# A change to a kernel

A Trainium2 kernel in Tile for eight cores. Each change is traced through the code before it is run; then its result is given, and at the end why.

## The inputs

From the reference program:

~~~python
kernel_name = 'mk_recurrent_d1_jaxref_r4_7fabcd'
_drawn_inputs = setup_float32
def setup_float32(seed: int=0):
    np.random.seed(seed)
    _w = jnp.asarray
    def _L0_attn_setup():
        import jax, jax.numpy as jnp
        import numpy as np
        B, S, D = (4, 512, 256)
        SCALE = 1.0 / np.sqrt(D)
        key = jax.random.key(0)
        k1, k2, k3 = jax.random.split(key, 3)
        x = jax.random.normal(k1, (B, S, D), dtype=jnp.float32)
        bound = 1.0 / np.sqrt(D)
        W_qk = jax.random.uniform(k2, (D, D), minval=-bound, maxval=bound, dtype=jnp.float32)
        W_v = jax.random.uniform(k3, (D, D), minval=-bound, maxval=bound, dtype=jnp.float32)
        alibi_slope = jnp.full((1,), 0.5, dtype=jnp.float32)
        return {'x': x, 'W_qk': W_qk, 'W_v': W_v, 'alibi_slope': alibi_slope}
    _L0_attn_in = _L0_attn_setup()
    def _L0_ffn_setup():
        import math
        import jax, jax.numpy as jnp
        import numpy as np
        B, S, D, F, E = (8, 512, 256, 1024, 8)
        CAPACITY_FACTOR = 1.0
        key = jax.random.key(0)
        k1, k2, k3, k4 = jax.random.split(key, 4)
        x = jax.random.normal(k1, (B, S, D), dtype=jnp.float32)
        Wr = jax.random.normal(k2, (D, E), dtype=jnp.float32) * (1.0 / math.sqrt(D))
        W1 = jax.random.normal(k3, (E, D, F), dtype=jnp.float32) * (1.0 / math.sqrt(D))
        W2 = jax.random.normal(k4, (E, F, D), dtype=jnp.float32) * (1.0 / math.sqrt(F))
        return {'x': x, 'Wr': Wr, 'W1': W1, 'W2': W2}
    _L0_ffn_in = _L0_ffn_setup()
    _d = {'L0_attn_x': _L0_attn_in['x'], 'L0_attn_W_qk': _L0_attn_in['W_qk'], 'L0_attn_W_v': _L0_attn_in['W_v'], 'L0_attn_alibi_slope': _L0_attn_in['alibi_slope'], 'L0_ffn_Wr': _L0_ffn_in['Wr'], 'L0_ffn_W1': _L0_ffn_in['W1'], 'L0_ffn_W2': _L0_ffn_in['W2']}
    _x0 = _d['L0_attn_x']
    _d['L0_attn_x'] = jax.random.normal(jax.random.fold_in(jax.random.key(0), 1), (2, 2048, 256), dtype=_x0.dtype)
    del _x0
    return _d
def setup_float32(seed=0):
    import zlib
    import numpy as np
    out = dict(_drawn_inputs(seed))
    spreads = {}
    factors = {'L0_attn_W_qk': 3.262}
    for name, (base, spread) in spreads.items():
        noise = np.random.default_rng([zlib.crc32(name.encode()), seed]).standard_normal(out[name].shape)
        drawn = base * np.exp(spread * noise) if base else spread * noise
        out[name] = jnp.asarray(drawn.astype(out[name].dtype))
    for name, factor in factors.items():
        out[name] = (out[name] * factor).astype(out[name].dtype)
    return out
def setup_inputs():
    return {k: jnp.asarray(v).astype(jnp.bfloat16) for k, v in setup_float32(0).items()}
~~~

## The kernel

This version passes the check below. Parts that the changes do not touch are left out, as marked.

~~~python
import numpy as np
import concourse.bass as bass
from concourse import mybir
from concourse.libnrt import PhysicalAddress
from concourse.replica_groups import logical_to_physical_core_id, get_dma_mask_from_physical
BF = mybir.dt.bfloat16
F32 = mybir.dt.float32
I32 = mybir.dt.int32
ALU = mybir.AluOpType
ACT = mybir.ActivationFunctionType
AX = mybir.AxisListType
ENG = mybir.EngineType
D = 256
F = 1024
E = 8
CAP = 512
EPS = 1e-5
PHASES = (0, 1, 3, 2)
BANKS = {'b': 3, 't': 2, 'm': 2}
DIRECT = (2, 3)
def input_shard_spec():
    ax = ("core_a", "core_b", "hbm")
    return {"L0_ffn_W1": (ax, None, None), "L0_ffn_W2": (ax, None, None)}
def _percore():
    t = np.zeros((8, 36), np.float32)
    for c in range(8):
        t[c, 0] = c - 8
        t[c, 1] = -128 * (c % 4)
        t[c, 2] = c // 4
        t[c, 3:7] = [16 * (c // 4) + 4 * j + c % 4 for j in range(4)]
        t[c, 8:12] = [128 * ((c + s) % 4) for s in range(4)]
        for s in range(1, 4):
            t[c, 12 + 8 * (s - 1) + 4 * (c // 4) + (c + s) % 4] = 1.0
    return t
ORDER = """
13v 9t 15v 44g 11t 17v 10s 43g 19v 39g 12v 20v 18v 14v k2 21t 16v 129v 22s 25v 23s 40g 45s 26v 24v 27v 79v k2 124t 28v 29g 77v 78s 31g 42g 76v 41s 46v
k2 80t 94v 126g 81s 47v 95v 125s 48v 49v 103g 117v k3 50t 105s 51t 52v 82t 104v 118g 54v 53s 112s 55v 106t 119g 56t 83v 107s 57t 58v 96v 97g 108t 98s
60v 86t 59v 110g 109s 61v 72v 120t 64v 87s 84t 62g 68v 121s 65v 122t 69v 73v 85v 123s 101t 111g 102v 99t 66g 242t 127v 100s 128v 88v 115t 130v 243v
190t 116s 70g 113t 142v 131t 191v 143s 240t 74g 114v 144t 246t 132v 145v 263s 241v 146t 247v 133t 148t 192v 147v 166s 203t 149s 167v 244t 178v 193s
204v 168t 150t 179v 169s 245v 154s 134v 180t 155v 170t 151s 181v 135v 152g 248v 156t 139v 138v 172t 171s 136v 157v 137v 140v 89v 249s 182t 141v 173v
160t 194v 183v 174t 161v 90s 158t 250v 91v 175s 92v 184t 93v 176g 159s 195v 251v 205t 185s 162t 206v 207v 186t 208s 163v 164g 196t 187s 220t 209v 197v
188g 210v 222t 221v 224t 223v 211t 256t 225v 212s 198t 199t 257v 258t 200s 226v 213t 259v 227s 264g 201t 214v 252t 202v 254t 215t 275g 255v 253s 216t
228v 229v 286g 234t 217s 232t 235v 218t 266s 267v 260t 233v 219s 298g 268v 269v 230t 277s 278v 261t 231s 279v 288s 280v 236t 262s 289v 290t 300s 238v
237t 291v 301v 292v 239s 302t 303v 304v
"""
class _Plan:
    def __init__(self):
        self.ops, self.writer, self.readers = [], {}, {}
    def __call__(self, engs, fn, r="", w="", dur=0.0, pre=0.0, lat=0.0, ps=None, bias=0.0):
        if isinstance(engs, str):
            engs = {engs: dur}
        r, w = r.split(), w.split()
        i = len(self.ops)
        deps = sorted({p for k in r for p in self.writer[k]})
        self.ops.append(dict(i=i, engs=engs, fn=fn, deps=deps, pre=pre, lat=lat, ps=ps, bias=bias, r=r, w=w))
        for k in r:
            self.readers.setdefault(k, []).append(i)
        for k in w:
            self.writer.setdefault(k, []).append(i)
            if k in ("rxq", "stq"):
                self.writer[k] = [i]
        return i
def kernel(tc, ins, outs):
    nc = tc.nc
    x, out = ins["L0_attn_x"], outs[0]
    xf = x[:, :, :].rearrange("b s d -> (b s) d")
    of = out[:, :, :].rearrange("b s d -> (b s) d")
    pid = nc.sync.partition_id()
    pcore = nc.inline_tensor(_percore(), name="pcore_tab")
    with (
        tc.sbuf_pool(name="sb", bufs=1) as sb,
        tc.tile_pool(name="dr", bufs=1, space=bass.MemoryType.DRAM) as dr,
        tc.psum_pool(name="pb", bufs=BANKS["b"]) as pb,
        tc.psum_pool(name="pt", bufs=BANKS["t"]) as pt,
        tc.psum_pool(name="pm", bufs=BANKS["m"]) as pm,
        tc.psum_pool(name="pw", bufs=1) as pw,
    ):
        V, S, G, T = nc.vector, nc.scalar, nc.gpsimd, nc.tensor
        eng_of = {"v": V, "s": S, "g": G, "t": T}
        tiles = {}
        def new(name, shape, dtype=F32):
            tiles[name] = sb.tile(shape, dtype, name=name)
            return tiles[name]
        def bank(tag, name, shape, dtype=F32):
            tiles[name] = {"b": pb, "t": pt, "m": pm}[tag].tile(shape, dtype, name=name, tag=tag)
            return tiles[name]
        st_own, em_own = new("st_own", [128, 8]), new("em_own", [128, 4])
        st_all, em_all = new("st_all", [128, 8, 8]), new("em_all", [128, 8, 4])
        fin = [new(f"fin{j}", [128, 8, D], BF) for j in range(4)]
        gbuf = dr.tile([4, 8, 128, D], BF, name="gbuf")
        def iota(t, pattern, mul):
            G.iota(t[:], pattern=pattern, base=0, channel_multiplier=mul, allow_small_or_imprecise_dtypes=True)
        pmi = new("pmi", [128, 128])
        iota(pmi, [[1, 128]], -1)
# ... lines 95 to 100 left out
        ) as cc:
            sem_e, sem_s, sem_g, sem_f = cc.sems[0], cc.sems[1], cc.sems[2:6], cc.sems[6:10]
            with tc.manual_schedule(engines={ENG.PE, ENG.Activation, ENG.DVE, ENG.Pool}):
# ... lines 104 to 117 left out
                def load_keys(h, s):
                    return nc.sync.dma_start(out=xk[h][s - 1][:], in_=xv[bass.ds(bsel, 1), bass.ds((pid + s) % 4, 1), :, 2 * h:2 * h + 2].rearrange("b k p j d -> (b k p) j d"))
                wqk = new("wqk", [128, 2, D], BF)
                nc.sync.dma_start(out=wqk[:], in_=ins["L0_attn_W_qk"][:, :].rearrange("(a p) e -> p a e", p=128))
# ... lines 122 to 134 left out
                wp = pw.tile([128, 512], F32, name="wp")
                def keep_clock(n):
                    for _ in range(n):
                        T.matmul(wp[:], lhsT=warm[:, 0:128], rhs=warm[:], start=True, stop=True)
# ... lines 139 to 171 left out
                def centered(dst_ps, w, blk):
                    for a in range(2):
                        T.matmul(dst_ps, lhsT=(cent if a == blk else negj)[:], rhs=w[:, a, :], start=(a == 0), stop=(a == 1))
# ... lines 175 to 187 left out
                op = _Plan()
                def released(key, at):
                    op("x" + key, None, w=key, dur=0.0, pre=0.0, lat=at)
                for k, at in (("xo0", 3.65), ("xo1", 4.05), ("pc", 4.25), ("wqk", 5.05), ("xk01", 5.4), ("xk02", 5.8), ("xk03", 6.2), ("wv", 6.6), ("xk11", 7.0)):
                    released(k, at)
                def affine(e, out_, in_, scale, bias_):
                    if e == "s":
                        S.activation(out=out_, in_=in_, func=ACT.Identity, scale=scale, bias=bias_)
                    else:
                        eng_of[e].tensor_scalar(out=out_, in0=in_, scalar1=scale, scalar2=bias_, op0=ALU.mult, op1=ALU.add)
                def copy(e, out_, in_):
                    if e == "s":
                        S.copy(out_, in_)
                    else:
                        eng_of[e].tensor_copy(out_, in_)
                def evac(src, dst, r, w, shape_view, engs):
                    op(engs, lambda e: copy(e, shape_view(dst), tiles[src][:]), r=r, w=w)
                def transposes(name, src, n, r):
                    def fn(e):
                        ps = bank("t", name, [128, n, 128], BF)
                        for t in range(n):
                            T.transpose(ps[:, t, :], src(t), ident[:])
                    op("t", fn, r=r, w=name, dur=(0.107 if name.startswith("xops") else 0.066) * n, ps=("t", name))
                EV = {"v": 0.33, "s": 0.48}
                xoT = [new(f"xoT{h}", [128, 2, 2, 128], BF) for h in range(2)]
                mvo = new("mvo", [128, 4, 2])
                def stats(t):
                    st = new(f"st{t}", [128, 6])
                    def a(e):
                        V.bn_stats(out=st[:], in_=xown[t])
                    def b(e):
                        V.bn_aggr(out=mvo[:, t, :], in_=st[:])
                    op("v", a, r=f"xo{t // 2}", w=f"st{t}", dur=0.34)
                    op("v", b, r=f"st{t}", w="mvo", dur=0.07)
# ... lines 222 to 226 left out
                def logits(e):
                    lg = bank("m", "lg", [128, 4, E])
                    for j in range(4):
                        for i in range(4):
                            T.matmul(lg[:, j, :], lhsT=xoT[j // 2][:, i // 2, j % 2, :], rhs=(wrh, wrl)[i % 2][:, i // 2, :], start=(i == 0), stop=(i == 3))
# ... lines 232 to 242 left out
                def score_expert(e):
                    state["gate"] = V.tensor_tensor(out=cand[:], in0=ceq[:], in1=iota8[:].unsqueeze(1).broadcast_to([128, 4, E]), op=ALU.mult)
                op("v", score_expert, r="ceq", w="cand", dur=0.1)
                state = {}
                def argmax(e):
                    state["em"] = V.tensor_reduce(out=em_own[:], in_=cand[:], axis=AX.X, op=ALU.min)
                op("v", argmax, r="cand", w="em", dur=0.1)
                def share(e, all_, own, sem):
                    inc = cc.remote_dma_broadcast_einops(all_[:], own[:], remote_sem=sem, repeat="R p f -> S p R f")
                    cc.wait_inc(sem, inc, acquire=[all_[:]])
                def share_experts(e):
                    share(e, em_all, em_own, sem_e)
                    def after(dma):
                        tc.add_manual_dep(dma.ins, state["gate"].ins.name, mybir.DependencyInfo(mybir.DependencyClass.Sync, mybir.DependencyReason.DATA), reason="load behind the exchange")
                    for s in (2, 3):
                        after(load_keys(1, s))
                    for h in range(2):
                        after(nc.sync.dma_start(out=w1[h][:], in_=w1s[h]))
                    after(nc.sync.dma_start(out=w2[:], in_=ins["L0_ffn_W2"][0, :, :].rearrange("(a p) d -> p a d", p=128)))
# ... lines 262 to 279 left out
                BIG = 2.0 ** 100
                op("g", lambda e: G.tensor_scalar(out=npb[:], in0=pc[:, 1:2], scalar1=BIG, scalar2=None, op0=ALU.mult), r="pc", w="npb", dur=0.17)
                def penalty(e):
                    if e == "s":
                        S.activation(out=pen[:], in_=rel[:], func=ACT.Relu, scale=BIG, bias=npb[:])
                    else:
                        V.tensor_scalar(out=pen[:], in0=rel[:], scalar1=npc[:], scalar2=BIG, op0=ALU.is_gt, op1=ALU.mult)
                op({"v": 0.4, "s": 0.71}, penalty, r="npc npb rel", w="pen")
                op("v", lambda e: V.scalar_tensor_tensor(out=bias[0][:], in0=rel[:], scalar=slope[:], in1=pen[:], op0=ALU.mult, op1=ALU.subtract), r="pen rel", w="bias0", dur=0.6)
                em_v = em_all[:].rearrange("p (b k) j -> p b j k", b=2)
                dm = new("dm", [128, 32], BF)
                op("v", lambda e: V.tensor_scalar(out=m33[:, 1:33].rearrange("p (b j k) -> p b j k", b=2, j=4), in0=em_v, scalar1=pc[:, 0:1], scalar2=None, op0=ALU.is_equal), r="ex pc", w="m", dur=0.15)
                op("v", lambda e: V.tensor_tensor_scan(out=sc[:, 1:33], data0=ones32[:, 0:32], data1=m33[:, 1:33], initial=0.0, op0=ALU.mult, op1=ALU.add), r="m", w="sc", dur=0.12)
                op("v", lambda e: V.tensor_tensor(out=dm[:], in0=m33[:, 1:33], in1=m33[:, 0:32], op=ALU.subtract), r="m", w="dm", dur=0.09)
                def first_slot(e):
                    T.matmul(bank("b", "bps", [32, 1])[:], lhsT=sc[:, 0:32], rhs=ones[:], start=True, stop=True)
                def column_table(e):
                    ct = bank("b", "ct", [32, 129])
                    T.matmul(ct[:, 128:129], lhsT=m33[:, 0:32], rhs=ones[:], start=True, stop=True)
                    T.matmul(ct[:, 0:128], lhsT=dm[:], rhs=tri[:], start=True, stop=True)
                op("t", first_slot, r="sc", w="bps", dur=0.04, ps=("b", "bps"))
                op("t", column_table, r="m dm", w="ct", dur=0.12, ps=("b", "ct"))
                bnd = new("bnd", [32, 1])
                op("v", lambda e: V.tensor_copy(bnd[:], tiles["bps"][:]), r="bps", w="bnd", dur=0.07)
                op({"s": 0.16, "v": 0.14}, lambda e: copy(e, tab[:, 0:129], tiles["ct"][:]), r="ct", w="tab")
                ge = [new(f"ge{h}", [32, w_], BF) for h, w_ in ((0, 128), (1, 384))]
                for h, sl, d in ((0, slice(0, 128), 0.2), (1, slice(128, 512), 0.33)):
                    op("v", lambda e, h=h, sl=sl: V.tensor_scalar(out=ge[h][:], in0=iotas[:, sl], scalar1=bnd[:, 0:1], scalar2=None, op0=ALU.is_ge), r="bnd", w=f"ge{h}", dur=d)
                dv = {}
                def slots_0(e):
                    dps = bank("b", "dps0", [128, 1, 130])
                    T.matmul(dps[:, 0, :], lhsT=ge[0][:], rhs=tab[:], start=True, stop=True)
                def slots_1(e):
                    dps = bank("b", "dps1", [128, 3, 130])
                    for t in range(3):
                        T.matmul(dps[:, t, :], lhsT=ge[1][:, t * 128:(t + 1) * 128], rhs=tab[:], start=True, stop=True)
                op("t", slots_0, r="ge0 tab", w="dps0", dur=0.12, ps=("b", "dps0"))
                op("t", slots_1, r="ge1 tab", w="dps1", dur=0.3, ps=("b", "dps1"))
                idx = [new(f"idx{t}", [128, 1], I32) for t in range(4)]
                xe = [new(f"xe{t}", [128, D], BF) for t in range(4)]
# ... lines 320 to 322 left out
                for t in range(4):
                    h, i = min(t, 1), max(t - 1, 0)
                    cnt, junk = new(f"cnt{t}", [128, 1]), new(f"junk{t}", [128, 127], BF)
                    op("v", lambda e, h=h, i=i, cnt=cnt, junk=junk: V.tensor_scalar(out=junk[:], in0=tiles[f"dps{h}"][:, i, 0:127], scalar1=th[h][:, i:i + 1], scalar2=0.0, op0=ALU.is_le, op1=ALU.add, accum_out=cnt[:]), r=f"th{h} dps{h}", w=f"cnt{t}", dur=0.26)
                    op("v", lambda e, h=h, i=i, t=t, cnt=cnt: V.scalar_tensor_tensor(out=idx[t][:], in0=tiles[f"dps{h}"][:, i, 129:130], scalar=128.0, in1=cnt[:], op0=ALU.mult, op1=ALU.add), r=f"cnt{t} dps{h}", w=f"idx{t}", dur=0.07)
                    op("g", lambda e, t=t: G.indirect_dma_start(out=xe[t][:], out_offset=None, in_=xf, in_offset=bass.IndirectOffsetOnAxis(ap=idx[t][:], axis=0)), r=f"idx{t}" + (f" xeq{t - 1}" if t else ""), w=f"xeq{t}", dur=0.96)
                    op("d", None, r=f"xeq{t}", w=f"xe{t}", pre=0.5, dur=0.19, lat=0.75)
                NO = {"v": 0.26, "s": 0.49, "g": 0.53}
                xno = new("xno", [128, 4, D], BF)
# ... lines 332 to 335 left out
                for a in range(2):
                    transposes(f"xnops{a}", lambda t, a=a: xno[:, t, a * 128:(a + 1) * 128], 4, "xno")
                    op(EV, lambda e, a=a: copy(e, xnoT[a][:], tiles[f"xnops{a}"][:]), r=f"xnops{a}", w=f"xnoT{a}")
                def query(a):
                    def fn(e):
                        ps = bank("b", f"qps{a}", [128, 512])
                        for kk in range(2):
                            T.matmul(ps[:], lhsT=wqk[:, kk, a * 128:(a + 1) * 128], rhs=xnoT[kk][:].rearrange("p t q -> p (t q)"), start=(kk == 0), stop=(kk == 1))
                    return fn
                for a in range(2):
                    op("t", query(a), r="xnoT0 xnoT1 wqk", w=f"qps{a}", dur=0.5, ps=("b", f"qps{a}"))
                    op({"s": 0.48, "v": 0.6}, lambda e, a=a: S.mul(qT[a][:], tiles[f"qps{a}"][:], 1.0 / 16.0) if e == "s" else V.tensor_scalar(out=qT[a][:], in0=tiles[f"qps{a}"][:], scalar1=1.0 / 16.0, scalar2=None, op0=ALU.mult), r=f"qps{a}", w=f"qT{a}")
                lsh = [new(f"lsh{i}", [128, 4, E]) for i in range(3)]
                hp = new("hp", [128, 4])
                hsum, hinv = new("hsum", [128, 4]), new("hinv", [128, 4])
                op("v", lambda e: V.tensor_tensor(out=lsh[0][:], in0=tiles["lg"][:], in1=lmx[:].unsqueeze(2).broadcast_to([128, 4, E]), op=ALU.subtract), r="lg lmx", w="lsh0", dur=0.1)
                op("v", lambda e: V.tensor_tensor(out=lsh[1][:], in0=lsh[0][:], in1=rso.unsqueeze(2).broadcast_to([128, 4, E]), op=ALU.mult), r="lsh0 rso", w="lsh1", dur=0.1)
                op("s", lambda e: S.activation(out=lsh[2][:], in_=lsh[1][:], func=ACT.Exp), r="lsh1", w="lsh2", dur=0.12)
                op("v", lambda e: V.tensor_reduce(out=hsum[:], in_=lsh[2][:], axis=AX.X, op=ALU.add), r="lsh2", w="hsum", dur=0.1)
                op("v", lambda e: V.reciprocal(out=hinv[:], in_=hsum[:]), r="hsum", w="hinv", dur=0.09)
                op("v", lambda e: V.scalar_tensor_tensor(out=hp[:], in0=hinv[:], scalar=0.5, in1=rso, op0=ALU.mult, op1=ALU.mult), r="hinv rso", w="hp", dur=0.07)
                stm, sst = new("stm", [128, 3, 8, 8]), new("sst", [128, 3, 8])
                op("v", lambda e: V.tensor_tensor(out=stm[:], in0=st_all[:].rearrange("p r v -> p v r").unsqueeze(1).broadcast_to([128, 3, 8, 8]), in1=pc[:, 12:36].rearrange("p (s r) -> p s r", s=3).unsqueeze(2).broadcast_to([128, 3, 8, 8]), op=ALU.mult), r="exs pc", w="stm", dur=0.27)
                op("v", lambda e: V.tensor_reduce(out=sst[:], in_=stm[:], axis=AX.X, op=ALU.add), r="stm", w="sst", dur=0.27)
                xn = [new(f"xn{c}", [128, 3, D], BF) for c in range(4)]
                xnT = [[new(f"xnT{c}{a}", [128, 3, 128], BF) for a in range(2)] for c in range(4)]
                for c in range(4):
                    for k in range(3):
                        op(NO, lambda e, c=c, k=k: affine(e, xn[c][:, k, :], xk[c // 2][k][:, c % 2, :], sst[:, k, c:c + 1], sst[:, k, 4 + c:5 + c]), r=f"sst xk{c // 2}{k + 1}", w=f"xn{c}")
                    for a in range(2):
                        nm = f"xnps{c}{a}"
                        transposes(nm, lambda k, a=a, c=c: xn[c][:, k, a * 128:(a + 1) * 128], 3, f"xn{c}")
                        op({"v": 0.27, "s": 0.37}, lambda e, a=a, c=c, nm=nm: copy(e, xnT[c][a][:], tiles[nm][:]), r=nm, w=f"xnT{c}")
                wvT = new("wvT", [128, 2, D], BF)
                transposes("wvps", lambda i: wv[:, i % 2, (i // 2) * 128:(i // 2 + 1) * 128], 4, "wv")
                op(EV, lambda e: copy(e, wvT[:].rearrange("p a (b q) -> p (a b) q", b=2), tiles["wvps"][:]), r="wvps", w="wvT")
                emf, oh, oho = new("emf", [128, 32]), new("oh", [128, E, 32], BF), new("oho", [128, 4, E], BF)
                op({"v": 0.09, "g": 0.25}, lambda e: eng_of[e].tensor_copy(emf[:].rearrange("p (b j k) -> p b j k", b=2, j=4), em_v), r="ex", w="emf")
                op({"v": 0.34}, lambda e: V.tensor_tensor(out=oh[:], in0=emf[:].unsqueeze(1).broadcast_to([128, E, 32]), in1=iota8[:].unsqueeze(2).broadcast_to([128, E, 32]), op=ALU.is_equal), r="emf", w="oh")
                op({"v": 0.1}, lambda e: V.tensor_tensor(out=oho[:], in0=em_own[:].unsqueeze(2).broadcast_to([128, 4, E]), in1=iota8[:].unsqueeze(1).broadcast_to([128, 4, E]), op=ALU.is_equal), r="em", w="oho")
                before, e128 = new("before", [32, 4]), new("e128", [128, 4])
                op({"v": 0.13}, lambda e: V.tensor_scalar(out=before[:], in0=pc[0:32, 3:7], scalar1=iota32[:], scalar2=None, op0=ALU.is_gt), r="pc", w="before")
                op({"v": 0.07}, lambda e: V.tensor_scalar(out=e128[:], in0=em_own[:], scalar1=128.0, scalar2=1024.0, op0=ALU.mult, op1=ALU.add), r="em", w="e128")
                def column_counts(e):
                    cps = bank("m", "cps", [32, E])
                    for q in range(E):
                        T.matmul(cps[:, q:q + 1], lhsT=oh[:, q, :], rhs=ones[:], start=True, stop=True)
                op("t", column_counts, r="oh", w="cps", dur=0.25, ps=("m", "cps"))
                ccol = new("ccol", [32, 4, E], BF)
                op({"v": 0.1}, lambda e: V.tensor_tensor(out=ccol[:], in0=tiles["cps"][:].unsqueeze(1).broadcast_to([32, 4, E]), in1=before[:].unsqueeze(2).broadcast_to([32, 4, E]), op=ALU.mult), r="cps before", w="ccol")
                def ranks(e):
                    rk = bank("m", "rk", [128, 4, E])
                    flat = rk[:].rearrange("p j e -> p (j e)")
                    T.matmul(flat, lhsT=strict[:], rhs=oho[:].rearrange("p j e -> p (j e)"), start=True, stop=False)
                    T.matmul(flat, lhsT=ones32[0:32, :], rhs=ccol[:].rearrange("p j e -> p (j e)"), start=False, stop=True)
                op("t", ranks, r="oho ccol", w="rk", dur=0.12, ps=("m", "rk"))
                rnb = new("rnb", [128, 4])
                rsel, rown, big, rnk, cidx = new("rsel", [128, 4, E]), new("rown", [128, 4]), new("big", [128, 4]), new("rnk", [128, 4]), new("cidx", [128, 4], I32)
                op("v", lambda e: V.tensor_tensor(out=rsel[:], in0=tiles["rk"][:], in1=oho[:], op=ALU.mult), r="rk oho", w="rsel", dur=0.1)
                op("v", lambda e: V.tensor_reduce(out=rown[:], in_=rsel[:], axis=AX.X, op=ALU.add), r="rsel", w="rown", dur=0.1)
                rint, rdiv = new("rint", [128, 4], I32), new("rdiv", [128, 4], I32)
                op("v", lambda e: V.tensor_copy(rint[:], rown[:]), r="rown", w="rint", dur=0.07)
                op("v", lambda e: V.tensor_scalar(out=rdiv[:], in0=rint[:], scalar1=384, scalar2=None, op0=ALU.bitwise_and), r="rint", w="rdiv", dur=0.07)
                op("v", lambda e: V.tensor_scalar(out=big[:], in0=rown[:], scalar1=float(CAP), scalar2=65536.0, op0=ALU.is_ge, op1=ALU.mult), r="rown", w="big", dur=0.07)
                op("v", lambda e: V.tensor_tensor(out=rnk[:], in0=rown[:], in1=e128[:], op=ALU.add), r="rown e128", w="rnk", dur=0.07)
                op("v", lambda e: V.tensor_tensor(out=rnb[:], in0=rnk[:], in1=big[:], op=ALU.add), r="rnk big", w="rnb", dur=0.07)
                op("v", lambda e: V.scalar_tensor_tensor(out=cidx[:], in0=rdiv[:], scalar=7.0, in1=rnb[:], op0=ALU.mult, op1=ALU.add), r="rdiv rnb", w="cidx", dur=0.07)
                gs = [new(f"gs{t}", [128, D], BF) for t in range(4)]
                xeT = [new(f"xeT{t}", [128, 2, 128], BF) for t in range(4)]
                hT = [[new(f"hT{t}{h}", [128, 4, 128], BF) for h in range(2)] for t in range(4)]
                def up(t, h):
                    def fn(e):
                        ps = bank("b", f"hps{t}{h}", [128, 4, 128])
                        for fb in range(4):
                            for a in range(2):
                                T.matmul(ps[:, fb, :], lhsT=w1[h][:, a, fb * 128:(fb + 1) * 128], rhs=xeT[t][:, a, :], start=(a == 0), stop=(a == 1))
                    return fn
                def relu(t, h):
                    def fn(e):
                        if e == "s":
                            S.activation(out=hT[t][h][:], in_=tiles[f"hps{t}{h}"][:], func=ACT.Relu)
                        else:
                            V.tensor_scalar(out=hT[t][h][:], in0=tiles[f"hps{t}{h}"][:], scalar1=0.0, scalar2=None, op0=ALU.max)
                    return fn
                def down(t):
                    def fn(e):
                        ps = bank("m", f"yps{t}", [128, D])
                        for fb in range(8):
                            T.matmul(ps[:], lhsT=hT[t][fb // 4][:, fb % 4, :], rhs=w2[:, fb, :], start=(fb == 0), stop=(fb == 7))
                    return fn
                def send(t):
                    def fn(e):
                        inc = cc.remote_dma_broadcast_einops(gbuf[t], gs[t][:], remote_sem=sem_g[t], repeat="R p f -> S R p f")
                        state[f"sent{t}"] = inc
                    return fn
                for t in range(4):
                    nmu, xec = new(f"nmu{t}", [128, 1]), new(f"xec{t}", [128, D], BF)
                    def mean(e, t=t, nmu=nmu, xec=xec):
                        if e == "s":
                            S.activation(out=xec[:], in_=xe[t][:], func=ACT.Copy, scale=-1.0 / 256.0, accum_out=nmu[:])
                        else:
                            eng_of[e].tensor_scalar(out=xec[:], in0=xe[t][:], scalar1=-1.0 / 256.0, scalar2=0.0, op0=ALU.mult, op1=ALU.add, accum_out=nmu[:])
                    def center(e, t=t, nmu=nmu, xec=xec):
                        if e == "s":
                            S.activation(out=xec[:], in_=xe[t][:], func=ACT.Identity, bias=nmu[:])
                        else:
                            eng_of[e].tensor_scalar(out=xec[:], in0=xe[t][:], scalar1=nmu[:], scalar2=None, op0=ALU.add)
                    op({"s": 0.4, "v": 0.2}, mean, r=f"xe{t}", w=f"nmu{t}")
                    op({"s": 0.4, "v": 0.2, "g": 0.9}, center, r=f"nmu{t} xe{t}", w=f"xec{t}")
                    transposes(f"xeps{t}", lambda a, xec=xec: xec[:, a * 128:(a + 1) * 128], 2, f"xec{t}")
                    op({"v": 0.2, "s": 0.35}, lambda e, t=t: copy(e, xeT[t][:], tiles[f"xeps{t}"][:]), r=f"xeps{t}", w=f"xeT{t}")
                    for h in range(2):
                        op("t", up(t, h), r=f"xeT{t} w1_{h}", w=f"hps{t}{h}", dur=0.53, ps=("b", f"hps{t}{h}"))
                        op({"s": 0.48, "v": 0.6}, relu(t, h), r=f"hps{t}{h}", w=f"hT{t}{h}")
                    op("t", down(t), r=f"hT{t}0 hT{t}1 w2", w=f"yps{t}", dur=1.05, ps=("m", f"yps{t}"))
                    op({"s": 0.26, "v": 0.34}, lambda e, t=t: copy(e, gs[t][:], tiles[f"yps{t}"][:]), r=f"yps{t}", w=f"gs{t}")
                    op("g", send(t), r=f"gs{t}", w=f"gsq{t}", dur=0.1)
                    op("d", None, r=f"gsq{t}", w=f"gr{t}", pre=0.25, dur=1.46, lat=0.2)
                def attend_out(j):
                    def project(e):
                        oT = state[f"oT{j}"]
                        ps = bank("m", f"spo{j}", [128, D])
                        for a in range(2):
                            T.matmul(ps[:], lhsT=oT[:, a, :], rhs=wvT[:, a, :], start=(a == 0), stop=(a == 1))
                    op("t", project, r=f"oT{j} wvT" + (f" gg{j}" if j in DIRECT else ""), w=f"spo{j}", dur=0.27, ps=("m", f"spo{j}"))
                sn = [new(f"sn{j}", [128, D], BF) for j in range(4)]
                for j in range(4):
                    nch = j + 1
                    sbf = new(f"sbf{j}", [128, nch, 512])
                    mx, nmx, l, rl, rlh = (new(f"{nm}{j}", [128, w_]) for nm, w_ in (("mx", nch), ("nmx", 1), ("l", 1), ("rl", 1), ("rlh", 1)))
                    p = new(f"p{j}", [128, 4 * nch, 128], BF)
                    pT = new(f"pT{j}", [128, 4 * nch, 128], BF)
                    oT = new(f"oT{j}", [128, 2, 128], BF)
                    def score(c, j=j):
                        def fn(e):
                            ps = bank("b", f"sps{j}{c}", [128, 512])
                            for part in range(2):
                                for a in range(2):
                                    rhs = xnT[c][a][:].rearrange("p t q -> p (t q)") if part else xnoT[a][:, c, :]
                                    T.matmul(ps[:, 128:512] if part else ps[:, 0:128], lhsT=qT[a][:, j * 128:(j + 1) * 128], rhs=rhs, start=(a == 0), stop=(a == 1))
                        return fn
                    for c in range(nch):
                        op("t", score(c), r=f"qT0 qT1 xnoT0 xnoT1 xnT{c}", w=f"sps{j}{c}", dur=0.52, ps=("b", f"sps{j}{c}"))
                        op("v", lambda e, c=c, j=j, sbf=sbf, mx=mx: V.tensor_tensor_reduce(out=sbf[:, c, :], in0=tiles[f"sps{j}{c}"][:], in1=bias[j - c][:], scale=1.0, scalar=-3.0e38, op0=ALU.add, op1=ALU.max, accum_out=mx[:, c:c + 1]), r=f"sps{j}{c} bias{j - c}", w=f"sbf{j}", dur=0.61)
                    op("v", lambda e, mx=mx, nmx=nmx: V.tensor_reduce(out=nmx[:], in_=mx[:], axis=AX.X, op=ALU.max, negate=True), r=f"sbf{j}", w=f"nmx{j}", dur=0.07)
                    op("s", lambda e, p=p, sbf=sbf, nmx=nmx, l=l: S.activation(out=p[:].rearrange("p a b -> p (a b)"), in_=sbf[:].rearrange("p a b -> p (a b)"), func=ACT.Exp, bias=nmx[:], accum_out=l[:]), r=f"sbf{j} nmx{j}", w=f"p{j}", dur=0.29 + 0.425 * nch)
                    op("v", lambda e, rl=rl, l=l: V.reciprocal(out=rl[:], in_=l[:]), r=f"p{j}", w=f"rl{j}", dur=0.07)
                    op("v", lambda e, rl=rl, rlh=rlh, j=j: V.tensor_tensor(out=rlh[:], in0=rl[:], in1=hp[:, j:j + 1], op=ALU.mult), r=f"rl{j} hp", w=f"rlh{j}", dur=0.07)
                    for c in range(nch):
                        nm = f"pps{j}{c}"
                        transposes(nm, lambda b, p=p, c=c: p[:, 4 * c + b, :], 4, f"p{j}")
                        op(EV, lambda e, pT=pT, c=c, nm=nm: copy(e, pT[:, 4 * c:4 * c + 4, :], tiles[nm][:]), r=nm, w=f"pT{j}")
                    def values(a, j=j, nch=nch, pT=pT):
                        def fn(e):
                            ps = bank("m", f"ops{j}", [128, 2, 128]) if a == 0 else tiles[f"ops{j}"]
                            for kb in range(4 * nch):
                                key = xn[kb // 4][:, kb % 4 - 1, :] if kb % 4 else xno[:, kb // 4, :]
                                T.matmul(ps[:, a, :], lhsT=key[:, a * 128:(a + 1) * 128], rhs=pT[:, kb, :], start=(kb == 0), stop=(kb == 4 * nch - 1))
                        return fn
                    vr = f"pT{j} xno " + " ".join(f"xn{c}" for c in range(nch))
                    op("t", values(0), r=vr, w=f"opsa{j} ops{j}", dur=0.264 * nch, ps=("m", f"ops{j}"))
                    op("t", values(1), r=vr + f" opsa{j}", w=f"ops{j}", dur=0.264 * nch)
                    if j == PHASES[-1]:
                        for a in range(2):
                            op({"s": 0.16, "v": 0.2}, lambda e, oT=oT, j=j, a=a: copy(e, oT[:, a, :], tiles[f"ops{j}"][:, a, :]), r=f"opsa{j}" if a == 0 else f"ops{j}", w=f"oT{j}")
                    else:
                        op({"s": 0.26, "v": 0.34}, lambda e, oT=oT, j=j: copy(e, oT[:], tiles[f"ops{j}"][:]), r=f"ops{j}", w=f"oT{j}")
                    state[f"oT{j}"] = oT
                    state[f"rlh{j}"] = rlh
                    if j not in DIRECT:
                        attend_out(j)
                        op({"s": 0.36, "v": 0.39}, lambda e, j=j, rlh=rlh: S.activation(out=sn[j][:], in_=tiles[f"spo{j}"][:], func=ACT.Copy, scale=rlh[:]) if e == "s" else V.tensor_scalar(out=sn[j][:], in0=tiles[f"spo{j}"][:], scalar1=rlh[:], scalar2=None, op0=ALU.mult), r=f"spo{j} rlh{j}", w=f"sn{j}")
                op("s", lambda e: S.activation(out=wact[:, 1:2], in_=wact[:, 1:2], func=ACT.Tanh), r="xe1 lnv", w="tanhtab", dur=1.37)
                op.writer["stq"] = []
                gflat = gbuf[:].rearrange("t r p d -> (t r p) d")
                def gather(j):
                    def fn(e):
                        if j == PHASES[0]:
                            for t in range(4):
                                cc.wait_inc(sem_g[t], state[f"sent{t}"], acquire=[gbuf[t]])
                        G.indirect_dma_start(out=gt[j][:], out_offset=None, in_=gflat, in_offset=bass.IndirectOffsetOnAxis(ap=cidx[:, j:j + 1], axis=0), oob_is_err=False)
                    return fn
                for i, j in enumerate(PHASES):
                    op("g", gather(j), r="gr0 gr1 gr2 gr3 cidx" + (f" gtq{PHASES[i - 1]}" if i else ""), w=f"gtq{j}", dur=0.96)
                    op("d", None, r=f"gtq{j}", w=f"gt{j}", pre=0.5, dur=0.19, lat=0.75)
                    thn, pr, pr2 = (new(f"{nm}{j}", [128, D], BF) for nm in ("thn", "pr", "prs"))
                    op("s", lambda e, j=j, thn=thn: S.activation(out=thn[:], in_=gt[j][:], func=ACT.Tanh, scale=hp[:, j:j + 1]), r=f"gt{j} hp tanhtab", w=f"thn{j}", dur=0.4)
                    if j in DIRECT:
                        op("v", lambda e, j=j, thn=thn, pr=pr: V.scalar_tensor_tensor(out=pr[:], in0=thn[:], scalar=1.0, in1=gt[j][:], op0=ALU.add, op1=ALU.mult), r=f"thn{j} gt{j}", w=f"gg{j}", dur=0.34)
                        attend_out(j)
                        op("v", lambda e, j=j, pr=pr, pr2=pr2: V.scalar_tensor_tensor(out=pr2[:], in0=tiles[f"spo{j}"][:], scalar=state[f"rlh{j}"][:], in1=pr[:], op0=ALU.mult, op1=ALU.mult), r=f"spo{j} rlh{j} gg{j}", w=f"prs{j}", dur=0.4)
                    else:
                        op("v", lambda e, j=j, pr=pr: V.tensor_tensor(out=pr[:], in0=sn[j][:], in1=gt[j][:], op=ALU.mult), r=f"sn{j} gt{j}", w=f"pr{j}", dur=0.2)
                        op("v", lambda e, thn=thn, pr=pr, pr2=pr2: V.scalar_tensor_tensor(out=pr2[:], in0=thn[:], scalar=1.0, in1=pr[:], op0=ALU.add, op1=ALU.mult), r=f"thn{j} pr{j}", w=f"prs{j}", dur=0.34)
                    op("v", lambda e, j=j, pr2=pr2: V.tensor_tensor(out=fin[j][:, 0, :], in0=pr2[:], in1=xown[j], op=ALU.add), r=f"prs{j}", w=f"fin{j}", dur=0.2)
                    op(f"u{j}", None, r=f"fin{j}", w=f"snd{j}", dur=3.0)
                    for q in range(2):
                        op("store", None, r=f"snd{j} stq", w=f"stq st{j}{q}", dur=0.73, pre=-0.1)
                        op(f"e{j}{q}", None, r=f"st{j}{q}", w=f"end{j}{q}", dur=1.3)
                for tok in ORDER.split():
                    if tok[0] == "k":
                        keep_clock(int(tok[1:]))
                        continue
                    o = op.ops[int(tok[:-1])]
                    o["fn"](tok[-1])
            ov = of.rearrange("(b j k p) d -> j b p k d", b=2, j=4, k=4)
            for arm in tc.SwitchCoreId([ENG.Pool, ENG.SP]):
                node = int(arm) // 128
                r = arm.logical % 8
                dst = logical_to_physical_core_id(arm.logical - r, node)
                if r == 0:
                    cc.wait_entry_barrier(synchronizes=[em_all[:]])
                    n = 0
                    for q in range(1, 8):
                        n += bin(get_dma_mask_from_physical(logical_to_physical_core_id(arm.logical + q, node), dst)).count("1")
                    for j in PHASES:
                        cc.wait_inc(sem_f[j], n, acquire=[fin[j][:, 1:8]])
                        for b in range(2):
                            nc.sync.dma_start(out=ov[j, b], in_=fin[j][:, 4 * b:4 * b + 4, :])
                else:
                    pa = PhysicalAddress.from_phys(dst, node_id=node)
                    mask = get_dma_mask_from_physical(arm.pa.phys, dst)
                    for j in PHASES:
                        cc.remote_dma(fin[j][:, r, :], fin[j][:, 0, :], remote_sem=sem_f[j], pid=pa.pnc, routing_id=pa.rid, dma_engine_mask=mask)
~~~

## The check

Each version is built for the chip and then run in the instruction-level simulator with its race detector on. The run must end, and the outputs must be finite and agree with the reference within bounds. A version can fail by a data race, a semaphore race, a deadlock, NaN or inf, wrong values, a read of memory that it has not written, or a refusal by the build. The simulator fills memory that was never written with NaN and refuses most reads of bytes that still belong to an earlier tile. Tile gives a tile its slot at its first write; tiles of one tag take their slots in the order in which the code first writes them, while other ready work may be reordered; a deadlock over slots is found when the kernel is built.

## Change 1, to the kernel above

~~~diff
--- before.py
+++ after.py
@@ -15,9 +15,9 @@
 E = 8
 CAP = 512
 EPS = 1e-5
-PHASES = (0, 1, 3, 2)
+PHASES = (0, 1, 2, 3)
 BANKS = {'b': 3, 't': 2, 'm': 2}
-DIRECT = (2, 3)
+DIRECT = (3,)
 def input_shard_spec():
     ax = ("core_a", "core_b", "hbm")
     return {"L0_ffn_W1": (ax, None, None), "L0_ffn_W2": (ax, None, None)}
@@ -33,15 +33,15 @@
             t[c, 12 + 8 * (s - 1) + 4 * (c // 4) + (c + s) % 4] = 1.0
     return t
 ORDER = """
-13v 9t 15v 44g 11t 17v 10s 43g 19v 39g 12v 20v 18v 14v k2 21t 16v 129v 22s 25v 23s 40g 45s 26v 24v 27v 79v k2 124t 28v 29g 77v 78s 31g 42g 76v 41s 46v
-k2 80t 94v 126g 81s 47v 95v 125s 48v 49v 103g 117v k3 50t 105s 51t 52v 82t 104v 118g 54v 53s 112s 55v 106t 119g 56t 83v 107s 57t 58v 96v 97g 108t 98s
-60v 86t 59v 110g 109s 61v 72v 120t 64v 87s 84t 62g 68v 121s 65v 122t 69v 73v 85v 123s 101t 111g 102v 99t 66g 242t 127v 100s 128v 88v 115t 130v 243v
-190t 116s 70g 113t 142v 131t 191v 143s 240t 74g 114v 144t 246t 132v 145v 263s 241v 146t 247v 133t 148t 192v 147v 166s 203t 149s 167v 244t 178v 193s
-204v 168t 150t 179v 169s 245v 154s 134v 180t 155v 170t 151s 181v 135v 152g 248v 156t 139v 138v 172t 171s 136v 157v 137v 140v 89v 249s 182t 141v 173v
-160t 194v 183v 174t 161v 90s 158t 250v 91v 175s 92v 184t 93v 176g 159s 195v 251v 205t 185s 162t 206v 207v 186t 208s 163v 164g 196t 187s 220t 209v 197v
-188g 210v 222t 221v 224t 223v 211t 256t 225v 212s 198t 199t 257v 258t 200s 226v 213t 259v 227s 264g 201t 214v 252t 202v 254t 215t 275g 255v 253s 216t
-228v 229v 286g 234t 217s 232t 235v 218t 266s 267v 260t 233v 219s 298g 268v 269v 230t 277s 278v 261t 231s 279v 288s 280v 236t 262s 289v 290t 300s 238v
-237t 291v 301v 292v 239s 302t 303v 304v
+13v 9t 15v 44g 11t 17v 43g 10s 39g 19v 12v 18v 14v 16v k2 21t 20v 129v 22s 41g 25v 23s 45v 40s 24v 26v k2 124t 79v 29g 76g 77s 27v 78v 28v 42s 46v k1
+82t 31g 83v 125s 94v 47v 126g k3 80t 95v 48v 49v 97g 98s 81v 50t 51t 52v 53v 110g 86t 96s 54v 55v 56t 103g 127v 87s 101t 57t 58v 105g 102v 104s 99t
+59v 84t 60v 112g 100s 64v 108t 61v 72v 85s 131t 62g 68v 106t 109s 65v 69v 190t 73v 107v 111s 132v 128v 66g 222t 130v 119s 191v 113t 117s 115t 223v
+220t 118g 116s 114v 205t 70g 221v 142s 224t 143v 206v 203t 74g 154s 144t 225v 120t 155s 243t 145s 204v 241t 121s 244v 166s 156t 148t 157s 242v 167g
+146t 149s 178v 158t 207v 147s 179v 88v 226v 180t 208s 160t 159v 150t 181v 161v 227s 168t 184t 192v 169v 151v 182t 185s 152g 172t 183v 265s 170t 173v
+162t 171v 193s 89v 209v 186t 163s 194v 164g 228v 196t 187s 174t 90s 197v 188g 91v 92v 93v 133t 195v 175v 245t 134v 210v 135v 213t 229v 176g 246v 122t
+214s 198t 199t 123v 136v 211t 139v 200s 137v 138v 247t 140v 212v 141v 201t 248v 234t 202s 230t 235v 215t 266g 249v 231v 216t 250s 232t 217v 277g 233v
+218t 236t 219v 288g 251v 253t 268s 269v 255t 254v 237t 299g 256s 270v 252v 271v 279s 257t 280v 259t 238v 258s 260v 239t 290s 281v 261t 240v 282v 291v
+301s 262t 292v 263s 293v 302v 264s 303v 304t 305v 306v
 """
 class _Plan:
     def __init__(self):
@@ -380,7 +380,7 @@
                     cps = bank("m", "cps", [32, E])
                     for q in range(E):
                         T.matmul(cps[:, q:q + 1], lhsT=oh[:, q, :], rhs=ones[:], start=True, stop=True)
-                op("t", column_counts, r="oh", w="cps", dur=0.25, ps=("m", "cps"))
+                op("t", column_counts, r="oh", w="cps", dur=0.36, ps=("m", "cps"))
                 ccol = new("ccol", [32, 4, E], BF)
                 op({"v": 0.1}, lambda e: V.tensor_tensor(out=ccol[:], in0=tiles["cps"][:].unsqueeze(1).broadcast_to([32, 4, E]), in1=before[:].unsqueeze(2).broadcast_to([32, 4, E]), op=ALU.mult), r="cps before", w="ccol")
                 def ranks(e):
@@ -388,7 +388,7 @@
                     flat = rk[:].rearrange("p j e -> p (j e)")
                     T.matmul(flat, lhsT=strict[:], rhs=oho[:].rearrange("p j e -> p (j e)"), start=True, stop=False)
                     T.matmul(flat, lhsT=ones32[0:32, :], rhs=ccol[:].rearrange("p j e -> p (j e)"), start=False, stop=True)
-                op("t", ranks, r="oho ccol", w="rk", dur=0.12, ps=("m", "rk"))
+                op("t", ranks, r="oho ccol", w="rk", dur=0.24, ps=("m", "rk"))
                 rnb = new("rnb", [128, 4])
                 rsel, rown, big, rnk, cidx = new("rsel", [128, 4, E]), new("rown", [128, 4]), new("big", [128, 4]), new("rnk", [128, 4]), new("cidx", [128, 4], I32)
                 op("v", lambda e: V.tensor_tensor(out=rsel[:], in0=tiles["rk"][:], in1=oho[:], op=ALU.mult), r="rk oho", w="rsel", dur=0.1)
@@ -487,17 +487,24 @@
                         op(EV, lambda e, pT=pT, c=c, nm=nm: copy(e, pT[:, 4 * c:4 * c + 4, :], tiles[nm][:]), r=nm, w=f"pT{j}")
                     def values(a, j=j, nch=nch, pT=pT):
                         def fn(e):
-                            ps = bank("m", f"ops{j}", [128, 2, 128]) if a == 0 else tiles[f"ops{j}"]
+                            last = j == PHASES[-1]
+                            if a and last:
+                                ps = bank("b", f"opsb{j}", [128, 1, 128])
+                            else:
+                                ps = tiles[f"ops{j}"] if a else bank("m", f"ops{j}", [128, 2, 128])
                             for kb in range(4 * nch):
                                 key = xn[kb // 4][:, kb % 4 - 1, :] if kb % 4 else xno[:, kb // 4, :]
-                                T.matmul(ps[:, a, :], lhsT=key[:, a * 128:(a + 1) * 128], rhs=pT[:, kb, :], start=(kb == 0), stop=(kb == 4 * nch - 1))
+                                T.matmul(ps[:, 0 if last else a, :], lhsT=key[:, a * 128:(a + 1) * 128], rhs=pT[:, kb, :], start=(kb == 0), stop=(kb == 4 * nch - 1))
                         return fn
                     vr = f"pT{j} xno " + " ".join(f"xn{c}" for c in range(nch))
                     op("t", values(0), r=vr, w=f"opsa{j} ops{j}", dur=0.264 * nch, ps=("m", f"ops{j}"))
-                    op("t", values(1), r=vr + f" opsa{j}", w=f"ops{j}", dur=0.264 * nch)
+                    if j == PHASES[-1]:
+                        op("t", values(1), r=vr + f" opsa{j}", w=f"opsb{j}", dur=0.264 * nch, ps=("b", f"opsb{j}"))
+                    else:
+                        op("t", values(1), r=vr + f" opsa{j}", w=f"ops{j}", dur=0.264 * nch)
                     if j == PHASES[-1]:
                         for a in range(2):
-                            op({"s": 0.16, "v": 0.2}, lambda e, oT=oT, j=j, a=a: copy(e, oT[:, a, :], tiles[f"ops{j}"][:, a, :]), r=f"opsa{j}" if a == 0 else f"ops{j}", w=f"oT{j}")
+                            op({"s": 0.16, "v": 0.2}, lambda e, oT=oT, j=j, a=a: copy(e, oT[:, a, :], tiles[f"opsb{j}"][:, 0, :] if a else tiles[f"ops{j}"][:, 0, :]), r=f"opsb{j}" if a else f"ops{j}", w=f"oT{j}")
                     else:
                         op({"s": 0.26, "v": 0.34}, lambda e, oT=oT, j=j: copy(e, oT[:], tiles[f"ops{j}"][:]), r=f"ops{j}", w=f"oT{j}")
                     state[f"oT{j}"] = oT
@@ -522,8 +529,14 @@
                     op("s", lambda e, j=j, thn=thn: S.activation(out=thn[:], in_=gt[j][:], func=ACT.Tanh, scale=hp[:, j:j + 1]), r=f"gt{j} hp tanhtab", w=f"thn{j}", dur=0.4)
                     if j in DIRECT:
                         op("v", lambda e, j=j, thn=thn, pr=pr: V.scalar_tensor_tensor(out=pr[:], in0=thn[:], scalar=1.0, in1=gt[j][:], op0=ALU.add, op1=ALU.mult), r=f"thn{j} gt{j}", w=f"gg{j}", dur=0.34)
-                        attend_out(j)
-                        op("v", lambda e, j=j, pr=pr, pr2=pr2: V.scalar_tensor_tensor(out=pr2[:], in0=tiles[f"spo{j}"][:], scalar=state[f"rlh{j}"][:], in1=pr[:], op0=ALU.mult, op1=ALU.mult), r=f"spo{j} rlh{j} gg{j}", w=f"prs{j}", dur=0.4)
+                        if j == PHASES[-1]:
+                            gl = new(f"gl{j}", [128, D], BF)
+                            op({"v": 0.26, "s": 0.4, "g": 0.55}, lambda e, j=j, pr=pr, gl=gl: S.mul(gl[:], pr[:], state[f"rlh{j}"][:]) if e == "s" else eng_of[e].tensor_scalar(out=gl[:], in0=pr[:], scalar1=state[f"rlh{j}"][:], scalar2=None, op0=ALU.mult), r=f"rlh{j} gg{j}", w=f"gl{j}")
+                            attend_out(j)
+                            op("v", lambda e, j=j, gl=gl, pr2=pr2: V.tensor_tensor(out=pr2[:], in0=tiles[f"spo{j}"][:], in1=gl[:], op=ALU.mult), r=f"spo{j} gl{j}", w=f"prs{j}", dur=0.34)
+                        else:
+                            attend_out(j)
+                            op("v", lambda e, j=j, pr=pr, pr2=pr2: V.scalar_tensor_tensor(out=pr2[:], in0=tiles[f"spo{j}"][:], scalar=state[f"rlh{j}"][:], in1=pr[:], op0=ALU.mult, op1=ALU.mult), r=f"spo{j} rlh{j} gg{j}", w=f"prs{j}", dur=0.4)
                     else:
                         op("v", lambda e, j=j, pr=pr: V.tensor_tensor(out=pr[:], in0=sn[j][:], in1=gt[j][:], op=ALU.mult), r=f"sn{j} gt{j}", w=f"pr{j}", dur=0.2)
                         op("v", lambda e, thn=thn, pr=pr, pr2=pr2: V.scalar_tensor_tensor(out=pr2[:], in0=thn[:], scalar=1.0, in1=pr[:], op0=ALU.add, op1=ALU.mult), r=f"thn{j} pr{j}", w=f"prs{j}", dur=0.34)
~~~

### Trace

1. Hunks in order.
- `PHASES` becomes (0,1,2,3) and `DIRECT` becomes (3,). This moves gather order, the `sem_f` wait order, which j takes the split `oT` copy, and brings `sn[2]` and `spo2` into the early path.
- `ORDER` is replaced whole. Emission order and engine letters change, and with them the first-write order of tags b (3 banks), t (2) and m (2).
- `column_counts` and `ranks` get a new `dur` only.
- `values`: for j=3 the a=1 half goes to a new tile `opsb3`, tag b. `ops3` keeps index 0. The copies follow.
- The tail for j=3: a new SBUF tile `gl3`, an op that scales `pr` by `rlh3`, then a two-tensor product with `spo3`.

2. Do the new token numbers name the intended ops? Attention ops per j are scores 2·nch, four statistics, transposes 2·nch, two `values`, then the copies. j=0 has 13 (190–202) and j=1 has 17 (203–219). j=2 is now 6+4+6+2+1+2=21 (220–240), and j=3 is 8+4+8+2+2=24 (241–264). The tanh op is then 265. Each non-direct phase has 11 ops: 266g, 277g and 288g start phases 0, 1 and 2, and 299g starts phase 3. There 302 is `gg3`, 303 `gl3`, 304 `spo3`, 305 `prs3`, 306 `fin3`. `ORDER` ends `303v 304t 305v 306v`, which agrees.

3. Is any op lost? From 44 to 306 every number with a function occurs. The absent ones (63, 67, 71, 75, 153, 165, 177, 189, 267, 272–276 and the like) are the `None` ops. In 9–43 the same numbers occur as in the passing string: 9–29, 31, 39–43. Nothing is dropped.

4. `29g` now precedes `27v 78v 28v`, where the passing string has `27v … 28v 29g`. Does op 29 read something that 27 or 28 writes? `share_experts` uses `state["gate"]`, set by `score_expert`; emitted too early it is a KeyError. The op calls for the two exchanges are left out. The printed evidence is indirect: in both strings 94v (reader of `exs`) stands before 47v and 126 (readers of `ex`), which fits 29 being the statistics exchange and 31 the expert exchange. 31g still follows 27v and 28v. This stays a residual risk, not a finding.

5. Tag b, three banks: the test used here is that each allocation needs the tile three earlier, and all before it, to be read out, which is enough to leave a bank free. First-write order is 50, 51, 86, 56, 57, 84, 190, 222, 220, 205, 224, 203, 243, 241, 148, 146, 158, 160, 184, 182, 172, 170, 245, 247, 262.
- First trips: 56 needs `bps` read (52v, emitted before); 57 needs `ct` (53v); 84 needs 86's tile (87s).
- On this test 190 needs `dps0` done: 58v, 60v, 61v all stand before it. On the same test 222 needs `dps1` done: its last readers 69v and 73v stand before it.
- Middle: 205 needs 191v; 224 needs 223v; 203 needs 221v; 243 needs 206v; 241 needs 225v; 148 needs 204v; 146 needs 244v; 158 needs 242v. All are earlier.
- Later: 160 needs 149s, 184 needs 147s, 182 needs 159v, 172 needs 161v, 170 needs 185s, 245 needs 183v, 247 needs 173v. The new 262 needs 170's tile, read by 171v long before.
No cycle arises here.

6. Tag m, two banks, the first writes within `ORDER`: 21, 131, 150, 162, 186, 174, 133, 198, 201, 215, 218, 236, 239, 261, 304. On the same kind of test, with the tile two earlier, 150 needs `lg` free; its printed late reader is 88v, emitted before 150t. By that test 162 needs 132v, 186 needs 151v, 174 needs 163s, 133 needs 187s, 198 needs 175v, 201 needs 134v, 215 needs 200s, 218 needs 202s, 236 needs 217v, 239 needs 219s, 261 needs 238v. Last, 304 needs `spo2`, read by 240v, which precedes it. The added `spo2` allocation therefore fits.

7. Tag t, two banks: 124, 82, 80, 101, 99, 108, 106, 113, 115, 144, 120, 156, 180, 168, 196, 213, 122, 211, 234, 230, 232, 253, 255, 257, 259. 80 needs 125s, 101 needs 83v, 99 needs 81v, 144 needs 114v, 180 needs 121s, 122 needs 197v, 234 needs 123v, 255 needs 233v, 257 needs 254v, 259 needs 256s. All are emitted earlier.

8. Is data ready in emission order, since Tile derives dependencies from it?
- 224t wants `xnT2`: 114v and 116s precede. 247t wants `xnT3`: 121s and 123v precede.
- 215t wants 212v and 214s; 236t wants 231v, 233v, 235v; 261t wants 254v, 256s, 258s, 260v. All precede.
- 195v wants `hp` (93v); it stands two tokens after it.
- 141v precedes 266g, and sends 152g, 164g, 188g and 176g precede it too, so every `state[f"sent{t}"]` exists when `gather(0)` waits.
- 291v reads `sn2`, written by 240v earlier on the same line.
A linear order whose every producer comes first leaves no cross-engine cycle in the printed ops.

9. `values` for j=3. a=0 runs 16 matmuls into `ps[:, 0, :]` of `ops3`; a=1 runs 16 into `ps[:, 0, :]` of `opsb3`, shape [128,1,128]. The copy for a=1 reads `tiles["opsb3"][:, 0, :]`, and for a=0 `tiles["ops3"][:, 0, :]`. `ops3[:,1,:]` is never written and never read. 262t precedes 264s, and 263s follows 261t. Can 263s collide with 262t? The Trainium skill's PSUM page makes a collision a matter of one bank and quadrant; these are two live tiles, each padded to its own bank. The split removes that sharing.

10. The accumulation flags: `start=(kb == 0)` clears `has_written` bits of the whole bank. `opsb3` holds only one group, so nothing else in it can lose its partial sum.

11. `gl3`: 303v is `tensor_scalar` with `in0=pr` in bf16 SBUF and an fp32 [128,1] pointer scalar `rlh3`, written by 252v. 305v takes `spo3` from PSUM and `gl3` from SBUF. The PSUM page allows VectorE one tensor input from PSUM, and this has one. The algebra is spo·((tanh+1)·g·rlh), the former product with one more bf16 rounding.

12. Engine letters that moved. 45v takes the `is_gt` branch, giving 0 or 2^100; bias0 stays finite, and the mask agrees with the Relu form if `npc` is minus `pc[:, 1:2]`, a line left out. 43g and 39g precede it. 167g is a Pool `tensor_scalar` on SBUF only, listed in its engines. 76g uses `affine`, whose engines include g. 40–42 swap among s and g, both seen on these loop ops before.

13. The tail loops use `PHASES` on both sides. Receiver and senders index `sem_f[j]` separately, so order (0,1,2,3) matches the same counts n. Added SBUF is 512 bytes for `gl3` per partition; growth is small.

14. Weighing: no fault is found in printed lines. The riskiest new access is `opsb3` in tag b, closed by 171v before 262t and the read `tiles[f"opsb{j}"][:, 0, :]` after it. What remains is the unseen identity of op 29 and the `npc` branch. The forecast is a pass.

Verdict before the run: it passes the check (chance of passing: 86 in 100).

### Result

The version passed the check.

## Why change 1 passed

A near version read memory that it had not written, or went out of bounds:

~~~text
concourse.bass_interp.WorkerFailure: Worker process crashed during simulation: 3 (exit code 1), 4 (exit code 1), 6 (exit code 1), 7 (exit code 1)
Worker 3 raised RuntimeError: Attempt to read data for sbuf tensor fin0_117 (id: 8) accessed memory that's uninitialized
(The other workers' errors are in this exception's `raised`, and on stderr.)
~~~

From that version to this one:

~~~diff
--- before.py
+++ after.py
@@ -17,6 +17,6 @@
 EPS = 1e-5
 PHASES = (0, 1, 2, 3)
-BANKS = {"b": 3, "t": 2, "m": 2}
-DIRECT = (2, 3)
+BANKS = {'b': 3, 't': 2, 'm': 2}
+DIRECT = (3,)
 def input_shard_spec():
     ax = ("core_a", "core_b", "hbm")
@@ -34,4 +34,13 @@
     return t
 ORDER = """
+13v 9t 15v 44g 11t 17v 43g 10s 39g 19v 12v 18v 14v 16v k2 21t 20v 129v 22s 41g 25v 23s 45v 40s 24v 26v k2 124t 79v 29g 76g 77s 27v 78v 28v 42s 46v k1
+82t 31g 83v 125s 94v 47v 126g k3 80t 95v 48v 49v 97g 98s 81v 50t 51t 52v 53v 110g 86t 96s 54v 55v 56t 103g 127v 87s 101t 57t 58v 105g 102v 104s 99t
+59v 84t 60v 112g 100s 64v 108t 61v 72v 85s 131t 62g 68v 106t 109s 65v 69v 190t 73v 107v 111s 132v 128v 66g 222t 130v 119s 191v 113t 117s 115t 223v
+220t 118g 116s 114v 205t 70g 221v 142s 224t 143v 206v 203t 74g 154s 144t 225v 120t 155s 243t 145s 204v 241t 121s 244v 166s 156t 148t 157s 242v 167g
+146t 149s 178v 158t 207v 147s 179v 88v 226v 180t 208s 160t 159v 150t 181v 161v 227s 168t 184t 192v 169v 151v 182t 185s 152g 172t 183v 265s 170t 173v
+162t 171v 193s 89v 209v 186t 163s 194v 164g 228v 196t 187s 174t 90s 197v 188g 91v 92v 93v 133t 195v 175v 245t 134v 210v 135v 213t 229v 176g 246v 122t
+214s 198t 199t 123v 136v 211t 139v 200s 137v 138v 247t 140v 212v 141v 201t 248v 234t 202s 230t 235v 215t 266g 249v 231v 216t 250s 232t 217v 277g 233v
+218t 236t 219v 288g 251v 253t 268s 269v 255t 254v 237t 299g 256s 270v 252v 271v 279s 257t 280v 259t 238v 258s 260v 239t 290s 281v 261t 240v 282v 291v
+301s 262t 292v 263s 293v 302v 264s 303v 304t 305v 306v
 """
 class _Plan:
@@ -52,6 +61,4 @@
                 self.writer[k] = [i]
         return i
-    def order(self, free, bufs):
-        return []
 def kernel(tc, ins, outs):
     nc = tc.nc
@@ -539,5 +546,4 @@
                         op("store", None, r=f"snd{j} stq", w=f"stq st{j}{q}", dur=0.73, pre=-0.1)
                         op(f"e{j}{q}", None, r=f"st{j}{q}", w=f"end{j}{q}", dur=1.3)
-                op.order({"t": 4.0, "v": 3.7, "s": 3.2, "g": 3.1, "d": 6.0}, BANKS)
                 for tok in ORDER.split():
                     if tok[0] == "k":
~~~

The easiest place to break is emission. `op(...)` only records an entry; a function runs only when `for tok in ORDER.split():` reaches its number and calls `o["fn"](tok[-1])`. Moving j=2 out of `DIRECT` and adding `gl3` renumbers the later ops, so the string must be remade. It was. Attention is 190–202, 203–219, 220–240 and 241–264, `tanhtab` is 265, and the gathers are 266, 277, 288 and 299. The string ends `303v 304t 305v 306v`, so `gl3`, `spo3`, `prs3` and `fin3` run in that order. `fin0`, `fin1` and `fin2` are 271v, 282v and 293v.

The near version shows what the string prevents. Its `ORDER` is empty, its `order` method only does `return []`, and the call `op.order({"t": 4.0, ...}, BANKS)` drops that result. The token loop therefore emits nothing. The closing Switch arms still run `cc.remote_dma(fin[j][:, r, :], fin[j][:, 0, :], ...)`, starting with j=0. The message reports a read of that tile, `fin0_117`, uninitialized, for worker 3. Workers 4, 6 and 7 crashed as well, but their errors are not printed. The deciding rule is the check's own, in the message: no read of unwritten memory.

On a chip. No chip run of this version is shown, and a pass in the simulator leaves that open.

The trace in hindsight. Steps 2 and 3 decided it: the renumbering and the completeness of `ORDER`, recounted and correct. Step 14 names `opsb3` as the riskiest access, a real one, closed by 171v before 262t; the near version failed on emission instead. One detail is false: step 6 has 239 wait for `219s`, while the new string emits `219v`; it still stands before 239t, so the argument about the bank holds. Step 7 starts tag t at 124 and leaves out the earlier transposes, presumably 9t and 11t, whose release rests on left-out lines. Step 4 rested on unseen lines for op 29, and step 12 on the unseen `npc` and on op 76, whose line is also left out; the pass settles these for the simulator.

To carry over. When a kernel records ops and emits them from a hand-kept list of numbers, recount the numbering after any op is added or moved, and check that every op with a function, above all the writers of tiles read after the loop, occurs in the list after its producers.
